# Retimed square-sum, norm, scale and rounding steps in the static tick schedule of the fused QKV and attention kernel

A Trainium2 kernel in raw Bass, reviewed for correctness before it was run.

## The reference

~~~python
import numpy as np
import jax
import jax.numpy as jnp
def _softmax(x, axis=-1):
    return jax.nn.softmax(x, axis=axis)
def _gelu(x):
    return jax.nn.gelu(x, approximate=True)
def _silu(x):
    return jax.nn.silu(x)
def _sigmoid(x):
    return jax.nn.sigmoid(x)
def _layernorm(x, axis=-1, eps=1e-5):
    m = jnp.mean(x, axis=axis, keepdims=True)
    v = jnp.var(x, axis=axis, keepdims=True)
    return (x - m) / jnp.sqrt(v + eps)
def _scatter_add(tgt, idx, src, axis=0):
    return tgt.at[idx].add(src)
def _segment_sum(src, seg, n):
    return jax.ops.segment_sum(src, seg, n)
kernel_name = 'mk_conv_seq_d1_conv_nchw512_be1c3b'
def setup_inputs(seed: int = 0):
    np.random.seed(seed)
    _w = jnp.asarray
    def _rec_inputs():
        import jax
        import jax.numpy as jnp
        _gk = jax.random.key(seed)
        x = 7.22e-05 + 1 * jax.random.normal(jax.random.fold_in(_gk, 1), (16, 512, 32, 32), jnp.float32)
        return x
    x = _rec_inputs()
    def _L0_conv_setup():
        import jax, jax.numpy as jnp
        import numpy as np
        EPS_W = 0.0001
        EPS_PIX = 1e-08
        B_CONTRIB = 0.3
        def normalize_weight(w, eps=EPS_W):
            O = w.shape[0]
            fan_in = w.size // O
            wf = w.reshape(O, fan_in)
            n = jnp.linalg.norm(wf, axis=1, keepdims=True)
            alpha = np.float32(np.sqrt(1.0 / fan_in, dtype=np.float32))
            return (wf / (eps + alpha * n)).reshape(w.shape)
        def pixnorm(x, eps=EPS_PIX):
            return x / jnp.sqrt(jnp.mean(x * x, axis=-1, keepdims=True) + eps)
        key = jax.random.key(seed)
        k1, k2, k3 = jax.random.split(key, 3)
        B, C, H, W = (16, 512, 32, 32)
        x = jax.random.normal(k1, (B, C, H, W), dtype=jnp.float32)
        w_proj = jax.random.normal(k2, (3 * C, C, 1, 1), dtype=jnp.float32)
        w_out = jax.random.normal(k3, (C, C, 1, 1), dtype=jnp.float32)
        return {'x': x, 'w_proj': w_proj, 'w_out': w_out}
    _L0_conv_all = _L0_conv_setup()
    _L0_conv_in = {k: v for k, v in _L0_conv_all.items() if k in ('w_proj', 'w_out', )}
    del _L0_conv_all
    return {
        "x": x,
        "L0_conv_w_proj": _L0_conv_in["w_proj"],
        "L0_conv_w_out": _L0_conv_in["w_out"],
    }
def reference(x, L0_conv_w_proj, L0_conv_w_out):
    import jax
    import jax.numpy as jnp
    def _L0_conv_ref(x, w_proj, w_out):
        import jax, jax.numpy as jnp
        import numpy as np
        EPS_W = 0.0001
        EPS_PIX = 1e-08
        B_CONTRIB = 0.3
        def normalize_weight(w, eps=EPS_W):
            O = w.shape[0]
            fan_in = w.size // O
            wf = w.reshape(O, fan_in)
            n = jnp.linalg.norm(wf, axis=1, keepdims=True)
            alpha = np.float32(np.sqrt(1.0 / fan_in, dtype=np.float32))
            return (wf / (eps + alpha * n)).reshape(w.shape)
        def pixnorm(x, eps=EPS_PIX):
            return x / jnp.sqrt(jnp.mean(x * x, axis=-1, keepdims=True) + eps)
        B, C, H, W = x.shape
        N = H * W
        d_k = 64
        n_heads = C // d_k
        scale = np.float32(1.0 / np.sqrt(np.sqrt(d_k)))
        fan_in = np.float32(np.sqrt(C, dtype=np.float32))
        wp = normalize_weight(w_proj)[:, :, 0, 0] / fan_in
        wo = normalize_weight(w_out)[:, :, 0, 0] / fan_in
        xf = x.reshape(B, C, N)
        h = jnp.einsum('oc,bcn->bno', wp, xf)
        qkv = h.reshape(B, N, n_heads, 3 * d_k)
        q, k, v = jnp.split(qkv, 3, axis=-1)
        q = pixnorm(q) * scale
        k = pixnorm(k) * scale
        v = pixnorm(v)
        attn = jnp.einsum('bihd,bjhd->bijh', q, k)
        attn = jax.nn.softmax(attn, axis=2)
        res = jnp.einsum('bijh,bjhd->bihd', attn, v)
        res = res.reshape(B, N, C)
        res = jnp.einsum('oc,bnc->bon', wo, res).reshape(B, C, H, W)
        a_c = np.float32(1.0 - B_CONTRIB)
        b_c = np.float32(B_CONTRIB)
        div = np.float32(np.sqrt(a_c * a_c + b_c * b_c, dtype=np.float32))
        return (a_c * x + b_c * res) / div
    def _gn(v, G=32, eps=1e-5):
        B_, C_, H_, W_ = v.shape
        g = v.reshape(B_, G, C_ // G, H_, W_)
        m = jnp.mean(g, axis=(2, 3, 4), keepdims=True)
        s = jnp.var(g, axis=(2, 3, 4), keepdims=True)
        return ((g - m) / jnp.sqrt(s + eps)).reshape(v.shape)
    def _ln_c(v, eps=1e-6):
        m = jnp.mean(v, axis=1, keepdims=True)
        s = jnp.var(v, axis=1, keepdims=True)
        return (v - m) / jnp.sqrt(s + eps)
    def _ln_t(v, eps=1e-5):
        m = jnp.mean(v, axis=-1, keepdims=True)
        s = jnp.var(v, axis=-1, keepdims=True)
        return (v - m) / jnp.sqrt(s + eps)
    def _to_tokens(v):
        B_, C_, H_, W_ = v.shape
        return v.reshape(B_, C_, H_ * W_).transpose(0, 2, 1)
    def _from_tokens(t, like):
        B_, C_, H_, W_ = like.shape
        return t.transpose(0, 2, 1).reshape(B_, C_, H_, W_)
    x = _L0_conv_ref(x, L0_conv_w_proj, L0_conv_w_out)
    return x
_drawn_inputs = setup_inputs
def setup_inputs(seed=0):
    import zlib
    import numpy as np
    out = dict(_drawn_inputs(seed))
    spreads = {}
    factors = {}
    for name, (base, spread) in spreads.items():
        noise = np.random.default_rng([zlib.crc32(name.encode()), seed]).standard_normal(out[name].shape)
        drawn = base * np.exp(spread * noise) if base else spread * noise
        out[name] = jnp.asarray(drawn.astype(out[name].dtype))
    for name, factor in factors.items():
        out[name] = (out[name] * factor).astype(out[name].dtype)
    return out
~~~

## The kernel before

This version deadlocked:

~~~text
DeadlockException: Deadlock detected!
simulate(): machine quiescent with 56 timeline(s) still parked — deadlock:
  core 0 I-14115: parked on SemWait { wait: SyncWait { sync_type: semaphore, id: 96, ant_name: Some("barrier_Pool_Activation_PE_DVE_SP_gather"), wait_mode: sem_ge_imm, wait_value: Some(4), wait_reg: None }, receive_overhead_ns: 8 }
  core 0 I-3281: parked on SemWait { wait: SyncWait { sync_type: semaphore, id: 119, ant_name: Some("reduced"), wait_mode: sem_ge_imm, wait_value: Some(8), wait_reg: None }, receive_overhead_ns: 7 }
  core 0 I-3283: parked on DeviceAcquire { device: Engine { engine: DVE, component: WAIT_STAGE }, role: OTHER, parts: DeviceParts { mask: 65535, mode: 0 } }
  core 0 I-3285: parked on DeviceAcquire { device: Engine { engine: DVE, component: WAIT_STAGE }, role: OTHER, parts: DeviceParts { mask: 65535, mode: 0 } }
  core 0 I-3287: parked on DeviceAcquire { device: Engine { engine: DVE, component: WAIT_STAGE }, role: OTHER, parts: DeviceParts { mask: 65535, mode: 0 } }
  core 0 I-3289: parked on DeviceAcquire { device: Engine { engine: DVE, component: WAIT_STAGE }, role: OTHER, parts: DeviceParts { mask: 65535, mode: 0 } }
  core 0 I-3291: parked on DeviceAcquire { device: Engine { engine: DVE, component: WAIT_STAGE }, role: OTHER, parts: DeviceParts { mask: 65535, mode: 0 } }
  core 0 I-3293: parked on DeviceAcquire { device: Engine { engine: DVE, component: WAIT_STAGE }, role: OTHER, parts: DeviceParts { mask: 65535, mode: 0 } }
[cut]
~~~

~~~python
from contextlib import ExitStack
from math import sqrt
import numpy as np
import concourse.bass as bass
from concourse import mybir
F32 = mybir.dt.float32
F32R = mybir.dt.float32r
F16 = mybir.dt.float16
I32 = mybir.dt.int32
ACT = mybir.ActivationFunctionType
ALU = mybir.AluOpType
AX = mybir.AxisListType
P = 128
B, C, H, W = 16, 512, 32, 32
N = H * W
D = 64
HEADS = C // D
PAIRS = HEADS // 2
O3 = 3 * C
CT = C // P
NT = N // P
NH = 512
PAIR_O = 6 * D
EPS_W = 1e-4
EPS_PIX = 1e-8
B_CONTRIB = 0.3
A_C, B_C = np.float32(1.0 - B_CONTRIB), np.float32(B_CONTRIB)
DIV = float(np.sqrt(A_C * A_C + B_C * B_C, dtype=np.float32))
FAN_IN = float(np.sqrt(C, dtype=np.float32))
ALPHA = float(np.sqrt(1.0 / C, dtype=np.float32))
QK_SCALE = 1.0 / sqrt(sqrt(D))
QK_UP = 2.0 ** 10
V_UP = 2.0 ** 12
WO_UP = 2.0 ** 14
PROB_SHIFT = 3.0
RSQRT_SEED = 1597463007.0
SLOTS = 64
TICKS = 4
UNIT_SLOTS = 4
HEAD_SLOTS = 8
PAIR_SLOTS = 16
def ticks(*offsets):
    return [round(TICKS * (PAIR_SLOTS * p + o)) for p in range(PAIRS) for o in offsets]
SCORE, EXP, HIGH_P, LOW_P = 1, 2, 3, 3
PV_LAG = 5
ATTEND, COPY_LOW, ADD_LOW = 0, 1, 2
ACT_HIGH = (3,)
PROJ_STEP = 0.75
PROJ_AT = ticks(*[-24 + 0.5 + PROJ_STEP * i for i in range(2 * NT)])
PROJ_COPY_AT = [at + 2 for at in PROJ_AT[1::2]]
REDUCE_AT = [at + 5 for at in PROJ_AT[1::2]]
NORM_AT = ticks(-11.75, -11.25, -10.75)
SCALE_AT = ticks(-10.25, -9.75, -7.5, -6.75)
HIGH_AT = ticks(-9.5, -9, -6.25, -5.75)
LOW_AT = ticks(-8.75, -8.25, -7.75, -5.5, -5, -4.5)
TURN_QK_AT = ticks(-4, -3, -2, 0.5, 2, 3.5)
COPY_QKT_AT = [at + 1 for at in TURN_QK_AT]
SPLIT_RES_AT = [TICKS * (UNIT_SLOTS * u + PV_LAG + 3) + 3 for u in range(2 * HEADS)]
TURN_RES_AT = [round(TICKS * o) for o in (27.25, 28, 39, 40, 55, 56, 70, 71)]
COPY_RES_AT = [at + 1 for at in TURN_RES_AT]
OUT_AT = [round(TICKS * (SLOTS + o)) for k in (8.5, 10.5, 15, 19.5, 21, 22.5, 24, 25.5) for o in (k, k + 0.5)]
ADD_OUT_AT = [at + 3 for at in OUT_AT[1::2]]
FINISH_AT = [at + 4 for at in ADD_OUT_AT]
SPLIT_AT = [round(TICKS * o) for o in (-27, -26.5, -26, -25.5, -25, -24.75, -24.5, -24)]
X_HIGH_AT = [at - 2 for at in SPLIT_AT]
FIRST_TICK = -33 * TICKS
LAST_TICK = (SLOTS + 30) * TICKS
def prepare_and_attend(nc, x, w_proj, w_out, out):
    x_in = x.rearrange("b (t p) h w -> b t p (h w)", p=P)
    out_v = out.rearrange("b (t p) h w -> b t p (h w)", p=P)
    wp_in = w_proj.rearrange("(m p) c a b -> p m (c a b)", p=P)
    wo_in = w_out.rearrange("(m p) c a b -> p m (c a b)", p=P)
    WP_TILES, WO_TILES = O3 // P, C // P
    W_TILES = WP_TILES + WO_TILES
    W_GROUPS = W_TILES // 4
    with ExitStack() as ctx:
        def sb(name, shape, dt):
            return ctx.enter_context(nc.sbuf_tensor(name, shape, dt))
        def pb(name, shape, dt):
            return ctx.enter_context(nc.psum_tensor(name, shape, dt))
        def sem(name):
            return ctx.enter_context(nc.semaphore(name))
        wpT_hi = sb("wpT_hi", [P, CT, O3], F32R)
        wpT_lo = sb("wpT_lo", [P, CT, O3], F32R)
        woT_hi = sb("woT_hi", [P, CT, C], F16)
        woT_lo = sb("woT_lo", [P, CT, C], F16)
        ident16 = sb("ident16", [P, P], F16)
        x_raw = sb("x_raw", [P, 2, NH], F32)
        x_hi = sb("x_hi", [P, CT, N], F32R)
        x_lo = sb("x_lo", [P, CT, N], F32R)
        proj = sb("proj", [P, NT, PAIR_O], F32)
        squares = sb("squares", [P, 2, PAIR_O], F32)
        ident32 = squares[:, 0, 0:P]
        sumsq = sb("sumsq", [P, NT, 6], F32)
        rs = sb("rs", [P, NT, 6], F32)
        rs_t = sb("rs_t", [P, NT, 6], F32)
        rs_unit = sb("rs_unit", [P, NT, 6], F32)
        qk_pair = sb("qk_pair", [P, NT, 2, 5 * D], F16)
        qkT = sb("qkT", [P, 2, 3, N], F16)
        VCOLS = 2 * D + 1
        v_pair = sb("v_pair", [P, 4, NT, VCOLS + 1], F16)
        e_tile = sb("e_tile", [P, 2, 2, NH], F32)
        probs = sb("probs", [P, 2, 2, NT, NH], F16)
        pv_low = sb("pv_low", [P, 2, D], F32)
        pv_sum = sb("pv_sum", [P, 4, D], F32)
        inv_sum = sb("inv_sum", [P, 4], F32)
        res_pair = sb("res_pair", [P, 2, 2, NT, 2 * D], F16)
        resT = sb("resT", [P, 2, CT, N], F16)
        x_res = sb("x_res", [P, 2, NH], F32)
        shift = sb("shift", [P, 1], F32)
        w_sumsq = sb("w_sumsq", [P, W_TILES], F32)
        w_rs = sb("w_rs", [P, W_TILES], F32)
        w_rs_t = e_tile[:, 1, 0, 0:W_TILES]
        w_raw = probs[:, :, :, :, :].rearrange("p a b j n -> p (a b j n)").bitcast(F32) \
            .rearrange("p (m c) -> p m c", c=C)
        w_scratch = e_tile[:, 0, 0, :]
        ps_score = pb("ps_score", [P, 2, 2, NH], F32)
        ps_pv = pb("ps_pv", [P, 2, NH], F32)
        ps_proj = pb("ps_proj", [P, NH], F32)
        ps_aux = pb("ps_aux", [P, NH], F32)
        ps_aux16 = ps_aux[:, :].bitcast(F16)
        w_loaded = [sem(f"w_loaded{g}") for g in range(W_GROUPS)]
        ident_made = sem("ident_made")
        consts_set = sem("consts_set")
        w_squared = sem("w_squared")
        w_step = sem("w_step")
        w_scaled = sem("w_scaled")
        w_turned = sem("w_turned")
        w_high = sem("w_high")
        w_low = sem("w_low")
        x_loaded = [sem(f"x_loaded{i}") for i in range(2)]
        x_high = sem("x_high")
        x_split = sem("x_split")
        proj_done = sem("proj_done")
        squared = sem("squared")
        proj_copied = sem("proj_copied")
        reduced = sem("reduced")
        norm_step = sem("norm_step")
        scaled = sem("scaled")
        qk_high = sem("qk_high")
        v_high = sem("v_high")
        qk_low = sem("qk_low")
        v_low = sem("v_low")
        qk_turned = sem("qk_turned")
        qkT_copied = sem("qkT_copied")
        scores_done = sem("scores_done")
        exp_done = sem("exp_done")
        probs_high = sem("probs_high")
        probs_high_act = sem("probs_high_act")
        probs_low = sem("probs_low")
        pv_done = sem("pv_done")
        pv_low_copied = sem("pv_low_copied")
        pv_inverted = sem("pv_inverted")
        pv_added = sem("pv_added")
        res_scaled = sem("res_scaled")
        res_high = sem("res_high")
        res_low = sem("res_low")
        res_turned = sem("res_turned")
        resT_copied = sem("resT_copied")
        out_done = sem("out_done")
        x_res_loaded = [sem(f"x_res_loaded{i}") for i in range(2)]
        out_added = sem("out_added")
        out_scaled = sem("out_scaled")
        out_stored = [sem(f"out_stored{i}") for i in range(2)]
        def after(eng, semaphore, count):
            if isinstance(count, int) and count <= 0:
                return
            eng.wait_ge(semaphore, count)
        def timeline(eng, task):
            span = SLOTS * TICKS
            def body(b, prev=True, cur=True, nxt=True):
                for s in range(span):
                    if prev and s + span <= LAST_TICK:
                        task(b - 1, s + span)
                    if cur:
                        task(b, s)
                    if nxt and s - span >= FIRST_TICK:
                        task(b + 1, s - span)
            body(-1, prev=False, cur=False)
            body(0, prev=False)
            with eng.Fori(1, B - 1) as b:
                body(b)
            body(B - 1, nxt=False)
            body(B, cur=False, nxt=False)
        block = ctx.enter_context(nc.Block())
        @block.gpsimd
        def _(pool):
            pool.memset(ident32, 0.0).then_inc(ident_made, 1)
            pool.memset(ident16[:, :], 0.0).then_inc(ident_made, 1)
            pool.wait_ge(ident_made, 2)
            for t in (ident32, ident16[:, :]):
                pool.affine_select(out=t, in_=t, compare_op=ALU.not_equal, fill=1.0, base=0,
                                   pattern=[[-1, P]], channel_multiplier=1).then_inc(ident_made, 1)
        @block.sync
        def _(sp):
            def load_x(b, piece):
                n = 8 * b + piece
                after(sp, x_split, n - 1)
                sp.dma_start(x_raw[:, piece % 2, :],
                             x_in[bass.ds(b, 1), piece // 2, :, (piece % 2) * NH:(piece % 2 + 1) * NH]
                             .rearrange("a p n -> p (a n)")).then_inc(x_loaded[piece % 2], 16)
            def load_residual(b, k):
                after(sp, out_stored[k % 2], 16 * (4 * b + k // 2))
                sp.dma_start(x_res[:, k % 2, :],
                             x_in[bass.ds(b, 1), k // 2, :, (k % 2) * NH:(k % 2 + 1) * NH]
                             .rearrange("a p n -> p (a n)")).then_inc(x_res_loaded[k % 2], 16)
            def store(b, k):
                sp.wait_ge(out_scaled, 8 * b + k + 1)
                sp.dma_start(out_v[bass.ds(b, 1), k // 2, :, (k % 2) * NH:(k % 2 + 1) * NH]
                             .rearrange("a p n -> p (a n)"),
                             x_res[:, k % 2, :]).then_inc(out_stored[k % 2], 16)
            def task(b, s):
                for piece, at in enumerate(SPLIT_AT):
                    if at - 2 * TICKS == s:
                        load_x(b, piece)
                if s == OUT_AT[0] - 4 * TICKS:
                    load_residual(b, 0)
                    load_residual(b, 1)
                for k, at in enumerate(FINISH_AT):
                    if at + 1 == s:
                        store(b, k)
                        if k + 2 < len(FINISH_AT):
                            load_residual(b, k + 2)
            for g in range(W_GROUPS):
                src = wp_in[:, 4 * g:4 * g + 4, :] if 4 * g < WP_TILES else wo_in
                sp.dma_start(w_raw[:, 4 * g:4 * g + 4, :], src).then_inc(w_loaded[g], 16)
            timeline(sp, task)
            for i in range(2):
                sp.wait_ge(out_stored[i], 16 * 4 * B)
        @block.scalar
        def _(act):
            def square(b, n):
                act.wait_ge(proj_done, 32 * b + n + 1)
                after(act, reduced, 32 * b + n - 1)
                act.activation(squares[:, n % 2, :], ps_proj[:, 0:PAIR_O], ACT.Square).then_inc(squared, 1)
            def copy_proj(b, n):
                if n % (NT // 2) == 0:
                    done = 8 * b + n // (NT // 2) - 1
                    after(act, qk_low, 2 * done)
                    after(act, v_low, done)
                act.activation(proj[:, n % NT, :], ps_proj[:, 0:PAIR_O], ACT.Copy).then_inc(proj_copied, 1)
            def high(b, j, part):
                p, tiles = j // 2, slice((j % 2) * NT // 2, (j % 2 + 1) * NT // 2)
                src = proj[:, tiles, :].rearrange("p n (h g d) -> p n h g d", g=3, d=D)
                dst = qk_pair[:, tiles, :, :]
                if part == 0:
                    act.wait_ge(scaled, 2 * (8 * b + j + 1))
                    after(act, qk_turned, 6 * (4 * b + p))
                    act.activation(dst[:, :, :, 0:D], src[:, :, :, 0, :], ACT.Copy).then_inc(qk_high, 1)
                    after(act, pv_done, PAIR_SLOTS * (4 * b + p - 1))
                    heads = slice(2 * (p % 2), 2 * (p % 2) + 2)
                    act.activation(v_pair[:, heads, tiles, 0:D].rearrange("p h n d -> p n h d"),
                                   src[:, :, :, 2, :], ACT.Copy).then_inc(v_high, 1)
                else:
                    for hh in range(2):
                        twice = dst[:, :, hh, D:5 * D].rearrange("p n (e g d) -> p n e g d", g=2, d=D)
                        act.activation(twice[:, :, :, 1, :],
                                       src[:, :, hh, 1:2, :].broadcast_to([P, NT // 2, 2, D]),
                                       ACT.Copy).then_inc(qk_high, 1)
            def copy_qkT(b, m):
                h, a = m // 3, m % 3
                act.wait_ge(qk_turned, 24 * b + m + 1)
                after(act, scores_done, 8 * (8 * b + h - 1))
                act.activation(qkT[:, h % 2, a, :], ps_aux16, ACT.Copy).then_inc(qkT_copied, 1)
            def exp(b, t):
                act.wait_ge(scores_done, SLOTS * b + t + 1)
                after(act, probs_low, SLOTS * b + t - 1)
                act.activation(e_tile[:, t % 2, :, :], ps_score[:, t % 2, :, :], ACT.Exp,
                               bias=shift[:, 0:1], scale=1.0 / (QK_UP * QK_UP)).then_inc(exp_done, 1)
            def high_probs(b, t):
                u, k = t // UNIT_SLOTS, t % UNIT_SLOTS
                after(act, pv_done, UNIT_SLOTS * (16 * b + u - 1))
                act.wait_ge(exp_done, SLOTS * b + t + 1)
                act.activation(probs[:, u % 2, 0, 2 * k:2 * k + 2, :], e_tile[:, t % 2, :, :],
                               ACT.Copy).then_inc(probs_high_act, 1)
            def high_x(b, piece):
                ct, half = piece // 2, slice((piece % 2) * NH, (piece % 2 + 1) * NH)
                act.wait_ge(x_loaded[piece % 2], 16 * (4 * b + piece // 2 + 1))
                after(act, proj_done, 32 * b)
                act.activation(x_hi[:, ct, half], x_raw[:, piece % 2, :], ACT.Copy).then_inc(x_high, 1)
            def copy_resT(b, m):
                act.wait_ge(res_turned, 8 * b + m + 1)
                after(act, out_done, 8 * b)
                act.activation(resT[:, m % 2, m // 2, :], ps_aux16, ACT.Copy).then_inc(resT_copied, 1)
            def copy_low(b, t):
                act.wait_ge(pv_done, SLOTS * b + t + 1)
                after(act, pv_added, SLOTS * b + t - 1)
                act.activation(pv_low[:, t % 2, :], ps_pv[:, t % 2, D + 1:VCOLS], ACT.Copy) \
                    .then_inc(pv_low_copied, 1)
            def finish(b, k):
                act.wait_ge(out_added, 8 * b + k + 1)
                act.activation(x_res[:, k % 2, :], x_res[:, k % 2, :], ACT.Copy,
                               scale=float(A_C) / DIV).then_inc(out_scaled, 1)
            def task(b, s):
                slot, tick = divmod(s, TICKS)
                if 0 <= slot - PV_LAG < SLOTS and tick == COPY_LOW:
                    copy_low(b, slot - PV_LAG)
                if 0 <= slot < SLOTS and tick == EXP:
                    exp(b, slot)
                if 0 <= slot < SLOTS and tick == HIGH_P and slot % UNIT_SLOTS in ACT_HIGH:
                    high_probs(b, slot)
                for n, at in enumerate(PROJ_COPY_AT):
                    if at == s:
                        square(b, n)
                        copy_proj(b, n)
                for j, at in enumerate(HIGH_AT):
                    if at == s:
                        high(b, j // 2, j % 2)
                for m, at in enumerate(COPY_QKT_AT):
                    if at == s:
                        copy_qkT(b, m)
                for m, at in enumerate(COPY_RES_AT):
                    if at == s:
                        copy_resT(b, m)
                for k, at in enumerate(FINISH_AT):
                    if at == s:
                        finish(b, k)
                for piece, at in enumerate(X_HIGH_AT):
                    if at == s:
                        high_x(b, piece)
            for m in range(W_TILES):
                act.wait_ge(w_loaded[m // 4], 16)
                if m:
                    act.wait_ge(w_squared, m)
                act.activation(w_scratch, w_raw[:, m, :], ACT.Square,
                               accum_out=w_sumsq[:, m:m + 1]).then_inc(w_squared, 1)
            for m in range(W_TILES):
                act.wait_ge(w_turned, m + 1)
                turned = ps_score[:, m % 2, 0, :].rearrange("p (t o) -> p t o", o=P)
                if m < WP_TILES:
                    act.activation(wpT_hi[:, :, m * P:(m + 1) * P], turned, ACT.Copy).then_inc(w_high, 1)
                else:
                    o = (m - WP_TILES) * P
                    act.activation(woT_hi[:, :, o:o + P], turned, ACT.Copy, scale=WO_UP).then_inc(w_high, 1)
            act.wait_ge(consts_set, 4)
            timeline(act, task)
        @block.vector
        def _(dve):
            def rsqrt_seed(y, a, step):
                dve.tensor_scalar(y.bitcast(I32), a.bitcast(I32), -0.5, RSQRT_SEED, ALU.mult, ALU.add) \
                   .then_inc(step, 1)
            def rsqrt_newton(y, a, t, step, done, first, end):
                for i in range(first, end):
                    dve.wait_ge(step, done + 3 * i)
                    dve.tensor_tensor(t, y, y, ALU.mult).then_inc(step, 1)
                    dve.wait_ge(step, done + 3 * i + 1)
                    dve.scalar_tensor_tensor(out=t, in0=t, scalar=-0.5, in1=a, op0=ALU.mult,
                                             op1=ALU.mult).then_inc(step, 1)
                    dve.wait_ge(step, done + 3 * i + 2)
                    dve.scalar_tensor_tensor(out=y, in0=t, scalar=1.5, in1=y, op0=ALU.add,
                                             op1=ALU.mult).then_inc(step, 1)
            RSQRT_STEPS = 13
            def split_x(b, piece):
                n = 8 * b + piece
                ct, half = piece // 2, slice((piece % 2) * NH, (piece % 2 + 1) * NH)
                dve.wait_ge(x_high, n + 1)
                dve.tensor_tensor(x_lo[:, ct, half], x_raw[:, piece % 2, :],
                                  x_hi[:, ct, half].bitcast(F32), ALU.subtract).then_inc(x_split, 1)
            def reduce(b, n):
                dve.wait_ge(squared, 32 * b + n + 1)
                if n % NT == 0:
                    after(dve, norm_step, (RSQRT_STEPS + 2) * (4 * b + n // NT))
                dve.tensor_reduce(sumsq[:, n % NT, :],
                                  squares[:, n % 2, :].rearrange("p (g d) -> p g d", d=D), AX.X,
                                  ALU.add).then_inc(reduced, 1)
            def norms(b, p, part):
                done = (RSQRT_STEPS + 2) * (4 * b + p)
                if part == 0:
                    dve.wait_ge(reduced, 32 * b + NT * (p + 1))
                    after(dve, scaled, 4 * (4 * b + p))
                    dve.tensor_scalar(sumsq[:, :, :], sumsq[:, :, :], D * EPS_PIX, None, ALU.add) \
                       .then_inc(norm_step, 1)
                    dve.wait_ge(norm_step, done + 1)
                    rsqrt_seed(rs[:, :, :], sumsq[:, :, :], norm_step)
                    rsqrt_newton(rs[:, :, :], sumsq[:, :, :], rs_t[:, :, :], norm_step, done + 2, 0, 1)
                elif part == 1:
                    rsqrt_newton(rs[:, :, :], sumsq[:, :, :], rs_t[:, :, :], norm_step, done + 2, 1, 3)
                else:
                    rsqrt_newton(rs[:, :, :], sumsq[:, :, :], rs_t[:, :, :], norm_step, done + 2, 3, 4)
                    dve.wait_ge(norm_step, done + RSQRT_STEPS + 1)
                    dve.tensor_tensor(rs[:, :, :], rs[:, :, :], rs_unit[:, :, :], ALU.mult) \
                       .then_inc(norm_step, 1)
            def scale(b, j):
                p, tiles = j // 4, slice(2 * (j % 4), 2 * (j % 4) + 2)
                dve.wait_ge(proj_copied, 32 * b + NT * (p + 1))
                dve.wait_ge(norm_step, (RSQRT_STEPS + 2) * (4 * b + p + 1))
                v = proj[:, tiles, :].rearrange("p n (g d) -> p n g d", d=D)
                r = rs[:, tiles, :].unsqueeze(3).broadcast_to([P, 2, 6, D])
                dve.tensor_tensor(v, v, r, ALU.mult).then_inc(scaled, 1)
            def low(b, j, part):
                p, tiles = j // 2, slice((j % 2) * NT // 2, (j % 2 + 1) * NT // 2)
                src = proj[:, tiles, :].rearrange("p n (h g d) -> p n h g d", g=3, d=D)
                if part < 2:
                    dst = qk_pair[:, tiles, part, 0:4 * D].rearrange("p n (g e d) -> p n g e d", e=2, d=D)
                    dve.wait_ge(qk_high, 3 * (8 * b + j + 1))
                    dve.tensor_tensor(dst[:, :, :, 1, :], src[:, :, part, 0:2, :], dst[:, :, :, 0, :],
                                      ALU.subtract).then_inc(qk_low, 1)
                else:
                    heads = slice(2 * (p % 2), 2 * (p % 2) + 2)
                    dve.wait_ge(v_high, 8 * b + j + 1)
                    v = v_pair[:, heads, tiles, :].rearrange("p h n d -> p n h d")
                    dve.tensor_tensor(v[:, :, :, D + 1:VCOLS], src[:, :, :, 2, :], v[:, :, :, 0:D],
                                      ALU.subtract).then_inc(v_low, 1)
            dve_high = [k for k in range(UNIT_SLOTS) if k not in ACT_HIGH]
            def split_probs_high(b, t):
                u, k = t // UNIT_SLOTS, t % UNIT_SLOTS
                dve.wait_ge(exp_done, SLOTS * b + t + 1)
                after(dve, pv_done, UNIT_SLOTS * (16 * b + u - 1))
                dve.tensor_copy(probs[:, u % 2, 0, 2 * k:2 * k + 2, :], e_tile[:, t % 2, :, :]) \
                   .then_inc(probs_high, 1)
            def split_probs_low(b, t):
                u, k = t // UNIT_SLOTS, t % UNIT_SLOTS
                if k in ACT_HIGH:
                    dve.wait_ge(probs_high_act, len(ACT_HIGH) * (16 * b + u) + ACT_HIGH.index(k) + 1)
                else:
                    dve.wait_ge(probs_high, len(dve_high) * (16 * b + u) + dve_high.index(k) + 1)
                dve.tensor_tensor(probs[:, u % 2, 1, 2 * k:2 * k + 2, :], e_tile[:, t % 2, :, :],
                                  probs[:, u % 2, 0, 2 * k:2 * k + 2, :], ALU.subtract) \
                   .then_inc(probs_low, 1)
            def add_low(b, t):
                it = t % 4
                if it == 0:
                    after(dve, res_low, 16 * b + t // 4)
                dve.wait_ge(pv_low_copied, SLOTS * b + t + 1)
                dve.reciprocal(inv_sum[:, it:it + 1], ps_pv[:, t % 2, D:D + 1]).then_inc(pv_inverted, 1)
                dve.tensor_tensor(pv_sum[:, it, :], ps_pv[:, t % 2, 0:D], pv_low[:, t % 2, :],
                                  ALU.add).then_inc(pv_added, 1)
            def split_res(b, u):
                h, half = u // 2, u % 2
                cols = slice((h % 2) * D, (h % 2 + 1) * D)
                dve.wait_ge(pv_added, 4 * (16 * b + u + 1))
                dve.wait_ge(pv_inverted, 4 * (16 * b + u + 1))
                if u % 4 == 0:
                    after(dve, res_turned, 2 * (4 * b + u // 4 - 1))
                dve.tensor_tensor(pv_sum[:, :, :], pv_sum[:, :, :],
                                  inv_sum[:, :].unsqueeze(2).broadcast_to([P, 4, D]),
                                  ALU.mult).then_inc(res_scaled, 1)
                dve.wait_ge(res_scaled, 16 * b + u + 1)
                dve.tensor_copy(res_pair[:, u // 4 % 2, 0, 4 * half:4 * half + 4, cols], pv_sum[:, :, :]) \
                   .then_inc(res_high, 1)
                dve.wait_ge(res_high, 16 * b + u + 1)
                dve.tensor_tensor(res_pair[:, u // 4 % 2, 1, 4 * half:4 * half + 4, cols], pv_sum[:, :, :],
                                  res_pair[:, u // 4 % 2, 0, 4 * half:4 * half + 4, cols],
                                  ALU.subtract).then_inc(res_low, 1)
            def add_out(b, k):
                dve.wait_ge(out_done, 8 * b + k + 1)
                dve.wait_ge(x_res_loaded[k % 2], 16 * (4 * b + k // 2 + 1))
                dve.scalar_tensor_tensor(out=x_res[:, k % 2, :], in0=ps_aux[:, :],
                                         scalar=float(B_C) / float(A_C) / (V_UP * WO_UP),
                                         in1=x_res[:, k % 2, :], op0=ALU.mult,
                                         op1=ALU.add).then_inc(out_added, 1)
            def task(b, s):
                slot, tick = divmod(s, TICKS)
                for n, at in enumerate(REDUCE_AT):
                    if at == s:
                        reduce(b, n)
                for j, at in enumerate(NORM_AT):
                    if at == s:
                        norms(b, j // 3, j % 3)
                for j, at in enumerate(SCALE_AT):
                    if at == s:
                        scale(b, j)
                for j, at in enumerate(LOW_AT):
                    if at == s:
                        low(b, j // 3, j % 3)
                for k, at in enumerate(ADD_OUT_AT):
                    if at == s:
                        add_out(b, k)
                for piece, at in enumerate(SPLIT_AT):
                    if at == s:
                        split_x(b, piece)
                if 0 <= slot - PV_LAG < SLOTS and tick == ADD_LOW:
                    add_low(b, slot - PV_LAG)
                for u, at in enumerate(SPLIT_RES_AT):
                    if at == s:
                        split_res(b, u)
                if 0 <= slot < SLOTS and tick == HIGH_P and slot % UNIT_SLOTS not in ACT_HIGH:
                    split_probs_high(b, slot)
                if 0 <= slot < SLOTS and tick == LOW_P:
                    split_probs_low(b, slot)
            dve.memset(v_pair[:, :, :, D:D + 1], 1.0).then_inc(consts_set, 1)
            dve.memset(shift[:, :], PROB_SHIFT).then_inc(consts_set, 1)
            unit = rs_unit[:, :, :].rearrange("p n (h g) -> p (n h) g", g=3)
            dve.memset(unit[:, :, 0:2], sqrt(D) * QK_SCALE * QK_UP).then_inc(consts_set, 1)
            dve.memset(unit[:, :, 2:3], sqrt(D) * V_UP).then_inc(consts_set, 1)
            dve.wait_ge(consts_set, 4)
            dve.wait_ge(w_squared, W_TILES)
            dve.tensor_scalar(w_sumsq[:, :], w_sumsq[:, :], 1e-30, None, ALU.max).then_inc(w_step, 1)
            dve.wait_ge(w_step, 1)
            rsqrt_seed(w_rs[:, :], w_sumsq[:, :], w_step)
            rsqrt_newton(w_rs[:, :], w_sumsq[:, :], w_rs_t, w_step, 2, 0, 4)
            n = 1 + RSQRT_STEPS
            dve.wait_ge(w_step, n)
            dve.tensor_tensor(w_rs[:, :], w_rs[:, :], w_sumsq[:, :], ALU.mult).then_inc(w_step, 1)
            dve.wait_ge(w_step, n + 1)
            dve.tensor_scalar(w_rs[:, :], w_rs[:, :], ALPHA, EPS_W, ALU.mult, ALU.add).then_inc(w_step, 1)
            dve.wait_ge(w_step, n + 2)
            dve.tensor_scalar(w_rs[:, :], w_rs[:, :], FAN_IN, None, ALU.mult).then_inc(w_step, 1)
            dve.wait_ge(w_step, n + 3)
            dve.reciprocal(w_rs[:, :], w_rs[:, :]).then_inc(w_step, 1)
            dve.wait_ge(w_step, n + 4)
            for m in range(W_TILES):
                dve.tensor_scalar(w_raw[:, m, :], w_raw[:, m, :], w_rs[:, m:m + 1], None,
                                  ALU.mult).then_inc(w_scaled, 1)
            for m in range(W_TILES):
                dve.wait_ge(w_high, m + 1)
                turned = ps_score[:, m % 2, 0, :].rearrange("p (t o) -> p t o", o=P)
                if m < WP_TILES:
                    cols = slice(m * P, (m + 1) * P)
                    dve.tensor_tensor(wpT_lo[:, :, cols], turned, wpT_hi[:, :, cols].bitcast(F32),
                                      ALU.subtract).then_inc(w_low, 1)
                else:
                    cols = slice((m - WP_TILES) * P, (m - WP_TILES + 1) * P)
                    dve.scalar_tensor_tensor(out=woT_lo[:, :, cols], in0=turned, scalar=WO_UP,
                                             in1=woT_hi[:, :, cols], op0=ALU.mult,
                                             op1=ALU.subtract).then_inc(w_low, 1)
            dve.wait_ge(w_turned, W_TILES)
            timeline(dve, task)
        @block.tensor
        def _(pe):
            def project(b, n, part):
                p, nt = n // NT, n % NT
                if n == 0 and part == 0:
                    pe.wait_ge(x_split, 8 * (b + 1))
                if part == 0:
                    after(pe, proj_copied, 32 * b + n)
                pix, cols = slice(nt * P, (nt + 1) * P), slice(p * PAIR_O, (p + 1) * PAIR_O)
                for ct in range(part * CT // 2, (part + 1) * CT // 2):
                    pe.matmul(ps_proj[:, 0:PAIR_O], x_hi[:, ct, pix], wpT_hi[:, ct, cols],
                              start=(ct == 0), stop=False)
                    pe.matmul(ps_proj[:, 0:PAIR_O], x_hi[:, ct, pix], wpT_lo[:, ct, cols],
                              start=False, stop=False)
                    mm = pe.matmul(ps_proj[:, 0:PAIR_O], x_lo[:, ct, pix], wpT_hi[:, ct, cols],
                                   start=False, stop=(ct == CT - 1))
                if part == 1:
                    mm.then_inc(proj_done, 1)
            def aux_free(b, s):
                users = [(at, qkT_copied, 24, m + 1) for m, at in enumerate(TURN_QK_AT)]
                users += [(at, resT_copied, 8, m + 1) for m, at in enumerate(TURN_RES_AT)]
                users += [(at, out_added, 8, k + 1) for k, at in enumerate(OUT_AT[0::2])]
                past = [(at + SLOTS * TICKS * e, copied, per, count, e) for at, copied, per, count in users
                        for e in (-1, 0, 1) if at + SLOTS * TICKS * e < s
                        and not (isinstance(b, int) and not 0 <= b + e < B)]
                if past:
                    at, copied, per, count, e = max(past, key=lambda u: u[0])
                    pe.wait_ge(copied, per * (b + e) + count)
            def turn_qk(b, m, s):
                h, a = m // 3, m % 3
                first = (0, 2 * D, 3 * D)[a]
                if a == 0:
                    pe.wait_ge(qk_high, 6 * (4 * b + h // 2 + 1))
                    pe.wait_ge(qk_low, 4 * (4 * b + h // 2 + 1))
                aux_free(b, s)
                for nt in range(NT):
                    mm = pe.transpose(ps_aux16[:, nt * P:(nt + 1) * P],
                                      qk_pair[:, nt, h % 2, first:first + 2 * D], ident16[:, :])
                mm.then_inc(qk_turned, 1)
            def score(b, t):
                h, half, k = t // HEAD_SLOTS, t // UNIT_SLOTS % 2, t % UNIT_SLOTS
                if t % HEAD_SLOTS == 0:
                    pe.wait_ge(qkT_copied, 3 * (8 * b + h + 1))
                after(pe, exp_done, SLOTS * b + t - 1)
                q = qkT[:, h % 2, 0, half * NH:(half + 1) * NH]
                for jj in range(2):
                    keys = slice((2 * k + jj) * P, (2 * k + jj + 1) * P)
                    pe.matmul(ps_score[:, t % 2, jj, :], qkT[:, h % 2, 1, keys], q, start=True, stop=False)
                    mm = pe.matmul(ps_score[:, t % 2, jj, :], qkT[:, h % 2, 2, keys], q,
                                   start=False, stop=True)
                mm.then_inc(scores_done, 1)
            def attend(b, t):
                u, it = t // 4, t % 4
                h = u // 2
                if it == 0:
                    pe.wait_ge(probs_low, 4 * (16 * b + u + 1))
                    pe.wait_ge(v_high, 2 * (4 * b + h // 2 + 1))
                    pe.wait_ge(v_low, 2 * (4 * b + h // 2 + 1))
                after(pe, pv_added, SLOTS * b + t - 1)
                queries = slice(it * P, (it + 1) * P)
                for jt in range(NT):
                    parts = [(0, VCOLS), (1, D + 1)]
                    if jt == NT - 1:
                        parts.reverse()
                    for part, cols in parts:
                        mm = pe.matmul(ps_pv[:, t % 2, 0:cols], probs[:, u % 2, part, jt, queries],
                                       v_pair[:, h % 4, jt, 0:cols], start=(jt == 0 and part == 0),
                                       stop=(jt == NT - 1 and part == 0))
                mm.then_inc(pv_done, 1)
            def turn_res(b, m, s):
                p, part = m // 2, m % 2
                pe.wait_ge(res_low, 16 * b + 4 * (p + 1))
                aux_free(b, s)
                for it in range(NT):
                    mm = pe.transpose(ps_aux16[:, it * P:(it + 1) * P], res_pair[:, p % 2, part, it, :],
                                      ident16[:, :])
                mm.then_inc(res_turned, 1)
            def project_out(b, k, part, s):
                if k == 0 and part == 0:
                    pe.wait_ge(resT_copied, 8 * (b + 1))
                if part == 0:
                    aux_free(b, s)
                rows, pix = slice((k // 2) * P, (k // 2 + 1) * P), slice((k % 2) * NH, (k % 2 + 1) * NH)
                for ct in range(part * CT // 2, (part + 1) * CT // 2):
                    pe.matmul(ps_aux[:, :], woT_hi[:, ct, rows], resT[:, 0, ct, pix],
                              start=(ct == 0), stop=False)
                    pe.matmul(ps_aux[:, :], woT_hi[:, ct, rows], resT[:, 1, ct, pix],
                              start=False, stop=False)
                    mm = pe.matmul(ps_aux[:, :], woT_lo[:, ct, rows], resT[:, 0, ct, pix],
                                   start=False, stop=(ct == CT - 1))
                if part == 1:
                    mm.then_inc(out_done, 1)
            def task(b, s):
                slot, tick = divmod(s, TICKS)
                if 0 <= slot - PV_LAG < SLOTS and tick == ATTEND:
                    attend(b, slot - PV_LAG)
                if 0 <= slot < SLOTS and tick == SCORE:
                    score(b, slot)
                for j, at in enumerate(PROJ_AT):
                    if at == s:
                        project(b, j // 2, j % 2)
                for m, at in enumerate(TURN_QK_AT):
                    if at == s:
                        turn_qk(b, m, s)
                for m, at in enumerate(TURN_RES_AT):
                    if at == s:
                        turn_res(b, m, s)
                for j, at in enumerate(OUT_AT):
                    if at == s:
                        project_out(b, j // 2, j % 2, s)
            pe.wait_ge(ident_made, 4)
            for m in range(W_TILES):
                pe.wait_ge(w_scaled, m + 1)
                after(pe, w_low, m - 1)
                for ct in range(CT):
                    mm = pe.transpose(ps_score[:, m % 2, 0, ct * P:(ct + 1) * P],
                                      w_raw[:, m, ct * P:(ct + 1) * P], ident32)
                mm.then_inc(w_turned, 1)
            pe.wait_ge(w_high, W_TILES)
            pe.wait_ge(w_low, W_TILES)
            pe.wait_ge(consts_set, 4)
            timeline(pe, task)
_INS = {"x": "x", "L0_conv_w_proj": "w_proj", "L0_conv_w_out": "w_out"}
def kernel(**inputs):
    import concourse.bacc as _bacc
    from concourse.bass_utils import run_bass_kernel_spmd as _run
    nc = _bacc.Bacc("TRN2", target_bir_lowering=False, num_devices=1)
    arrays, args = {}, []
    for name, short in _INS.items():
        a = np.ascontiguousarray(inputs[name])
        arrays[f"in_{short}"] = a
        args.append(nc.dram_tensor(f"in_{short}", a.shape, mybir.dt.from_np(a.dtype),
                                   kind="ExternalInput").ap())
    args.append(nc.dram_tensor("out_0", (B, C, H, W), F32, kind="ExternalOutput").ap())
    prepare_and_attend(nc, *args)
    r = _run(nc, [arrays], core_ids=[0])
    return r.results[0]["out_0"]
~~~

## The change

The kernel runs projection, pixel norm, split-precision attention and output projection for 16 batches as one software pipeline. Each engine's program is generated from a table of ticks, and hand-placed semaphores order the engines. The change brings each `reduce` to one tick after its square and starts the norm steps one tick after the last `reduce` of a pair. The first scales and the first high-part copy are re-spaced to match, so every step of the pixel norm has its inputs earlier in the timeline.

~~~diff
--- before.py
+++ after.py
@@ -47,12 +47,12 @@
 ACT_HIGH = (3,)
 PROJ_STEP = 0.75
 PROJ_AT = ticks(*[-24 + 0.5 + PROJ_STEP * i for i in range(2 * NT)])
 PROJ_COPY_AT = [at + 2 for at in PROJ_AT[1::2]]
-REDUCE_AT = [at + 5 for at in PROJ_AT[1::2]]
-NORM_AT = ticks(-11.75, -11.25, -10.75)
-SCALE_AT = ticks(-10.25, -9.75, -7.5, -6.75)
-HIGH_AT = ticks(-9.5, -9, -6.25, -5.75)
+REDUCE_AT = [at + 3 for at in PROJ_AT[1::2]]
+NORM_AT = ticks(-11.25, -10.75, -10.25)
+SCALE_AT = ticks(-10, -9.5, -7.5, -6.75)
+HIGH_AT = ticks(-9.25, -9, -6.25, -5.75)
 LOW_AT = ticks(-8.75, -8.25, -7.75, -5.5, -5, -4.5)
 TURN_QK_AT = ticks(-4, -3, -2, 0.5, 2, 3.5)
 COPY_QKT_AT = [at + 1 for at in TURN_QK_AT]
 SPLIT_RES_AT = [TICKS * (UNIT_SLOTS * u + PV_LAG + 3) + 3 for u in range(2 * HEADS)]
~~~

## The check

The check is the build for the chip, then a run in the instruction-level simulator with its race detector on. The run must end, and the outputs must be finite and agree with the reference within bounds. The ways it can end:

A. it passes
B. a data race: two accesses to the same memory (SBUF, PSUM or DRAM) that nothing orders, a PSUM bank conflict among them
C. a semaphore race: a wait that different increments can meet, or an increment or clear that is not ordered with a wait and can change what the wait sees
D. deadlock or hang: instructions wait on each other for ever, whether the build finds the cycle, the simulator stops, or the run times out
E. NaN or inf turns up in an output or on the way
F. wrong values: finite, but they differ from the reference by more than the check allows
G. a read of memory that was never written or still holds another tile's data, or an access out of bounds
H. the build refuses the kernel: no space, an operand or instruction that the hardware rules do not allow, or a check of the builder such as low-precision accumulation
I. the chip stops the program with an error

## The review, before the run

**The reported deadlock.** For pair 0, squares and copies run on ACT at -89+6n, and `reduce` now runs on DVE at -88+6n, so the last is at -46. `NORM_AT` gives -45, -43, -41. `dve.wait_ge(reduced, 32 * b + NT * (p + 1))` therefore follows its eighth increment in DVE's own order. Before, it sat at -47 against a last reduce at -44. This cause is gone.

**Rest of the retimed chain.**
- Norm increments are 1+1+12+1 = 15 = `RSQRT_STEPS + 2`, which matches every wait.
- Scales are at -40, -38, -30, -27, after the norms (-41) and the last copy (-47).
- `high` is at -37/-36 and -25/-23. Its `scaled` thresholds 2 and 4 are met at -38 and -27.
- `low` is at -35 and -22, after `qk_high` at -36 and -23.
- `squares` is guarded by `reduced` n-1. `sumsq` is guarded by `norm_step`, `rs` by `scaled`, and `proj` by `qk_low`/`v_low` per half.
- `v_pair` reuse needs the attends of pair p-2, which end at 64p-48, before 64p-37.

**Other waits, tick against tick.**
- Scores, exp, probs and attend are safe: low probs at 16u+15, attend at 16u+20, and reuse at 16u+3 after the attend at 16u.
- `add_low` and `split_res` are safe (16u+34, then 16u+35).
- `res_pair` reuse is safe: 163 needs the turns at 109 and 112, and 227 needs those at 156 and 160.
- x loads are safe. SP may stall for a split, but no earlier DVE or ACT step needs a later SP step.
- Residual loads and stores are safe, with one DMA in flight per semaphore.
- No remaining cycle was found.

**Space and setup.** The eight PSUM banks and the SBUF total are unchanged from a version that built. `w_raw` over `probs` and `ident32` over `squares` are released by `w_turned` and `proj_done`.

**`ps_aux`, the least trusted place.** One bank serves the qk transposes, the result transposes and the output projection. Its only guard is `aux_free`, which looks for the latest earlier user with `at + SLOTS * TICKS * e < s`. The comparison is strict, so two users at one tick do not see each other. The table must never place two there, but it does.

- `TURN_QK_AT` for p=2 starts at 4·(32-4) = 112, which is m=12. `TURN_RES_AT` has 28·4 = 112, which is m=1.
- At tick 112 PE runs `turn_qk(b, 12)` and then `turn_res(b, 1)`. Both calls of `aux_free` find the user at 109 and wait for `resT_copied` 8b+1.
- The second set of transposes therefore overwrites `ps_aux16` with no wait for `qkT_copied` 24b+13.
- ACT's `copy_qkT(b, 12)` at 113 waits for `qk_turned` and for an older `scores_done` count, neither of which covers the second set of transposes, and reads the same bytes. `res_low` 16b+4 was reached around DVE tick 83 and adds no useful order.
- At 116, `max` keeps the first of two equal keys, the qk entry. `aux_free` in `turn_qk(b, 13)` thus does not wait for `copy_resT(b, 1)`; only the wait for `proj_copied` 32b+27 in `project(b, 27, 0)`, just before it at the same tick, covers that read.

This already occurs in batch 0.

From batch 1 there is another collision. `OUT_AT` for k=19.5 is 334, which is tick 78 of the next batch, and `TURN_QK_AT` for p=1 ends at 4·19.5 = 78.
- `project_out(b-1, 3, 0)` opens an accumulation, and `turn_qk(b, 11)` then overwrites the bank.
- Part 1 at tick 80 writes it without any wait while `copy_qkT(b, 11)` reads.
- The Trainium skill's PSUM page says a 2-byte transpose overwrites and clears the bank's written-bits, so the sum would also be lost.
- That page also says PE writing and ACT reading one bank and quadrant at once is a collision error.

Other neighbours are spaced well enough: 109→110→112, 42→47→48, 60→65→66 and 102→107→109.

Nothing else orders these accesses. The values would be wrong too, but the unordered PE write and ACT read come first.

**Numerics.** The hi/lo splits and scale factors are untouched. The softmax bias cancels through the ones column.

A 3%, B 86%, C 1%, D 4%, E 1%, F 3%, G 1%, H 0.5%, I 0.5%

Forecast: B

## The result

The version failed with a data race.

~~~text
PsumBankConflict: PSUM bank conflict (core 0): Activation READ(ps_aux) and the earlier PE WRITE(ps_aux) both use PSUM bank 7, partitions 0-31, and nothing orders them: the earlier instruction is PE instruction #998 and engine Activation is only synchronized with PE instructions through #990. Two engines may not access one 2048-byte PSUM bank within the same 32-partition quadrant at the same time, reads included and whether or not their bytes overlap (here partitions 0-127 on PE and 0-127 on Activation): the bank is one single-ported RAM per partition and the hardware does not arbitrate. On trn2 the NEFF runs to completion and NRT reports TRAINIUM_NC_ERROR_TYPE_PSUM_COLLISION (NRT_EXEC_COMPLETED_WITH_ERR, code 1004), a colliding read can return corrupted data and a colliding Activation or DVE write is mostly dropped; measured for every pairing of a PE write, an Activation read or write and a DVE read or write in one block, clean across quadrants and across banks. Order the two with a semaphore wait, or put them on different banks. (neuron-cc's scheduler fences such pairs, in a pass concourse does not run; Tile serializes the accesses to each PSUM bank.)
Prior Instruction I-7830 :  PE Matmult out=[dt.float16@ps_aux_set+896:[[1024, 128], [1, 128]]] in=[dt.float16@ident16_set:[[128, 128], [1, 128]], dt.float16@res_pair_set+1920:[[4096, 128], [1, 128]]] start_tensor_calc=True stop_tensor_calc=True is_transpose=True tile_size=(128, 128) tile_position=(0, 0)  update:S[res_turned]++1
Current Instruction I-787 : ACT Activation wait:S[scores_done]>=24 out=[dt.float16@qkT_set:[[6144, 128], [1, 1024]]] in=[dt.float16@ps_aux_set:[[1024, 128], [1, 1024]], 0, 1, 0] func=ActivationFunctionType.Copy  update:S[qkT_copied]++1
~~~

## The repair

A later version passed the same check. Against the failing version:

~~~diff
--- before.py
+++ after.py
@@ -56,9 +56,9 @@
 TURN_QK_AT = ticks(-4, -3, -2, 0.5, 2, 3.5)
 COPY_QKT_AT = [at + 1 for at in TURN_QK_AT]
 SPLIT_RES_AT = [TICKS * (UNIT_SLOTS * u + PV_LAG + 3) + 3 for u in range(2 * HEADS)]
-TURN_RES_AT = [round(TICKS * o) for o in (27.25, 28, 39, 40, 55, 56, 70, 71)]
+TURN_RES_AT = [round(TICKS * o) for o in (26.75, 27.25, 39, 40, 55, 56, 70, 71)]
 COPY_RES_AT = [at + 1 for at in TURN_RES_AT]
-OUT_AT = [round(TICKS * (SLOTS + o)) for k in (8.5, 10.5, 15, 19.5, 21, 22.5, 24, 25.5) for o in (k, k + 0.5)]
+OUT_AT = [round(TICKS * (SLOTS + o)) for k in (8.5, 10.5, 15, 20, 21.25, 22.5, 23.75, 25.25) for o in (k, k + 0.5)]
 ADD_OUT_AT = [at + 3 for at in OUT_AT[1::2]]
 FINISH_AT = [at + 4 for at in ADD_OUT_AT]
 SPLIT_AT = [round(TICKS * o) for o in (-27, -26.5, -26, -25.5, -25, -24.75, -24.5, -24)]
~~~

## Why

**The shared bank.** `ps_aux` is one PSUM bank, and `ps_aux16` is a view of it. The qk transposes, the result transposes and the output projection all write it. PE's guard before a new use is `aux_free`, which waits for one reader only (a copy, or the add after an output projection): that of the latest user with `at + SLOTS * TICKS * e < s`. The comparison is strict, so two users at one tick never see each other.

**The tie.** `TURN_QK_AT = ticks(-4, -3, -2, 0.5, 2, 3.5)` gives 4·(16·2 − 4) = 112 for the first transpose of p=2, which is m=12. In `TURN_RES_AT`, the entry 28 gives 4·28 = 112 for m=1. In `task`, PE runs `turn_qk` before `turn_res`. Both calls find the user at 4·27.25 = 109 and both wait for `resT_copied` 8b+1. Nothing makes the second wait for `qkT_copied`.

**The message, counted out.**
- The ACT instruction carries `wait:S[scores_done]>=24`. The code's threshold is `8 * (8 * b + h - 1)`, so 8b+h = 4, which means b=0 and h=4. It writes `qkT_set` from offset 0, so a=0. This is `copy_qkT(0, 12)`.
- The PE instruction increments `res_turned` and reads `res_pair_set+1920`. That is 1024 + 7·128: part 1, tile 7, with p even. Tick 112 makes it the last transpose of `turn_res(0, 1)`.
- ACT is synchronized through PE #990 and the conflict is with #998. The gap is 8, which is NT: the eight result transposes issued right after the eight qk transposes whose `qk_turned` ACT waited for.

**Why it appeared now.** Neither table was touched by the change. The earlier version stopped in a deadlock: DVE's norm wait at tick −47 came before its own last `reduce` at −44. With the last `reduce` at −46 and the norm at −45, the run gets as far as tick 112.

**The repair.**
- `TURN_RES_AT` is the line that removes the reported conflict. Its first two entries become ticks 107 and 109. At 109, `aux_free` finds 107 and waits for `resT_copied` 8b+1. At 112, `turn_qk` finds 109 and waits for 8b+2. The qk copy then has no rival until tick 116, whose guard waits for `qkT_copied` 8b·3+13. This is a cure, since the copies are now ordered by semaphores.
- It also closes a gap in `aux_free` at 116 that something else happened to cover.
- In `OUT_AT`, 19.5 becomes 20. The old value fell at tick 334, which is tick 78 of the next batch, where `TURN_QK_AT` for p=1 ends (4·19.5 = 78). The new value falls at 80, after that use, so `aux_free` waits for its copy. No run shows this collision: the failing run stopped earlier.
- The other `OUT_AT` shifts (21, 24, 25.5) break no tie. By the arithmetic they keep spacing: k=7's `add_out` moves from 107 to 106, ahead of the turn now at 107.

`aux_free` itself still has the strict comparison. The table is now free of ties, but nothing enforces that.

**Not settled.** The two lines were not run separately. Whether the old `OUT_AT` with only `TURN_RES_AT` changed would fail at the 78 tie is not run.

## On a chip

It would do harm. The Trainium skill's PSUM page says that a PE write and a ScalarE read on one bank and quadrant at once raise `PSUM_COLLISION`, and that colliding reads mostly return wrong data. By the code, PE can also replace the transposed q tiles with result tiles before ACT has copied them into `qkT`, which would be wrong even where no two accesses fall in the same cycle; no chip run is shown.

## The review in hindsight

The review was right, and it named the very pair the tool reported. The deciding step was to turn the tables into ticks for the one bank with three kinds of user, and to read `aux_free`'s comparison literally: "The comparison is strict, so two users at one tick do not see each other." From there 4·(32−4) and 28·4 both gave 112, and both guards resolved to the same old `resT_copied` count.

It also looked beyond the edited lines. The fault lay in tables the diff left alone, hidden behind the earlier deadlock, and the review first showed by order on DVE that this deadlock was gone. Its second collision, at tick 78 from batch 1, is not confirmed by the failing run, but the repair moves that entry, among others.

## What to carry to other kernels

When a buffer guard is computed from a static schedule, list every user's time modulo the period and look for equal entries, then check how the guard treats a tie. Do this for the whole schedule after a deadlock is fixed: the run now reaches code that the deadlock had kept from being tested. For PSUM, count users by bank and quadrant, since the skill's PSUM page makes a PE write and a ScalarE read there at the same time an error even at different addresses.
